# A change to a kernel

A Trainium2 kernel in Tile. Each change is traced through the code before it is run; then its result is given, and at the end why.

## The inputs

From the reference program:

~~~python
kernel_name = 'mk_gnn_resnorm_d4_gnn_r16_9bc49c'
~~~

The reference program's inputs, by name, type and shape:

~~~text
x: float32 [3125, 128]
src: int32 [50000]
dst: int32 [50000]
edge_attr_128: float32 [50000, 128]
edge_weight: float32 [50000]
L0_gnn_W1: float32 [128, 128]
L0_gnn_b1: float32 [128]
L0_gnn_W2: float32 [128, 128]
L0_gnn_b2: float32 [128]
L0_gnn_W3: float32 [128, 128]
L0_gnn_b3: float32 [128]
L1_gnn_weight_l: float32 [128, 128]
L1_gnn_weight_r: float32 [128, 128]
L1_gnn_att: float32 [1, 4, 32]
L1_gnn_bias: float32 [128]
L2_gnn_W_f: float32 [384, 128]
L2_gnn_b_f: float32 [128]
L2_gnn_W_s: float32 [384, 128]
L2_gnn_b_s: float32 [128]
L3_gnn_conv_W: float32 [10, 128, 128]
L3_gnn_conv_b: float32 [10, 128]
L3_gnn_ln_g: float32 [10, 128]
L3_gnn_ln_b: float32 [10, 128]
L3_gnn_res_W: float32 [128, 128]
L3_gnn_res_b: float32 [128]
L3_gnn_res_g: float32 [128]
L3_gnn_res_beta: float32 [128]
~~~

## The kernel

This version passes the check below. Parts that the changes do not touch are left out, as marked.

~~~python
import math
from contextlib import ExitStack
import concourse.bass as bass
import concourse.tile as tile
from concourse import mybir
from concourse._compat import with_exitstack
from concourse.masks import make_identity
F32 = mybir.dt.float32
I32 = mybir.dt.int32
BF16 = mybir.dt.bfloat16
AF = mybir.ActivationFunctionType
OP = mybir.AluOpType
AX = mybir.AxisListType
PSUM = bass.MemoryType.PSUM
DRAM = bass.MemoryType.DRAM
P = 128
D = 128
KC = 4
G = KC * P
ROWS = 7
BW = 464
CK = 5
LATE = 6
SC = 14
BLOCKS = ((0, 4), (4, 4), (8, 3), (11, 3))
SE = SC * P
NEAR = 40
SPAN = SC + 2 * NEAR
HEADS, HD = 4, 32
# ... lines 30 to 37 left out
def tile_gnn_stack(ctx: ExitStack, tc: tile.TileContext, a: dict, out: bass.AP):
    nc = tc.nc
    N = out.shape[0]
# ... lines 41 to 48 left out
    const = ctx.enter_context(tc.tile_pool(name="const", bufs=1))
    keep = ctx.enter_context(tc.tile_pool(name="keep", bufs=1))
    dram = ctx.enter_context(tc.tile_pool(name="dram", bufs=1, space=DRAM))
# ... lines 52 to 59 left out
    iota_f = const.tile([P, P], F32, name="iota_f")
    nc.gpsimd.iota(iota_f, pattern=[[1, P]], base=0, channel_multiplier=0,
# ... lines 62 to 89 left out
        tc.add_manual_dep(ins.ins, before.ins.name, ORDER, reason="their order")
# ... lines 91 to 102 left out
    def after_writers(ins, table):
        for w in writers.get(table.name, ()):
            tc.add_manual_dep(ins.ins, w.ins.name, SYNC, reason="rows that it may have written")
        return ins
    def scatter(table, index, cols, values, add):
        group = []
        for j, c in enumerate(cols):
# ... lines 110 to 112 left out
            for w in group:
                tc.declare_no_dep(s.ins, w.ins, reason="other rows of the table")
# ... lines 115 to 128 left out
    NS = NCH // SC
# ... lines 130 to 132 left out
    iota_p = const.tile([P, 1], F32, name="iota_p")
    nc.gpsimd.iota(iota_p, pattern=[[0, 1]], base=0, channel_multiplier=1,
                   allow_small_or_imprecise_dtypes=True)
    def stretches():
        dst = a["dst_r"]
        with (
            tc.tile_pool(name="sorted", bufs=1) as one,
            tc.tile_pool(name="sorted_ps", bufs=1, space=PSUM) as ps,
        ):
# ... lines 142 to 163 left out
            nc.vector.tensor_tensor(scr, run[:, :NCH], run[:, NEAR:], op=OP.is_equal)
# ... lines 165 to 175 left out
    def build():
        with (
            tc.tile_pool(name="build1", bufs=1) as b1,
            tc.tile_pool(name="build2", bufs=2) as b2,
            tc.tile_pool(name="build3", bufs=4) as b3,
            tc.tile_pool(name="build_ps", bufs=1, space=PSUM) as bps,
        ):
# ... lines 183 to 202 left out
            for g in range(NG):
                c0 = g * KC
                drow, srow, wrow = edge_rows(b2, g, held, ("dst_r", "src_r", "ew_r"))
                krow = b2.tile([P, G], F32, name="krow")
                nc.vector.scalar_tensor_tensor(krow, srow, float(NP), drow, op0=OP.mult, op1=OP.add)
                total = b3.tile([P, KC], F32, name="total")
                before = b3.tile([P, KC], F32, name="before")
                for j in range(KC):
                    kc = key[:, c0 + j:c0 + j + 1]
                    n = (j + 1) * P
                    scr = b2.tile([P, G], F32, name="scr")
                    nc.vector.scalar_tensor_tensor(scr[:, :G - j * P], krow[:, j * P:], kc, wrow[:, j * P:],
                                                   op0=OP.is_equal, op1=OP.mult,
                                                   accum_out=total[:, j:j + 1])
                    scr = b2.tile([P, G], F32, name="scr")
                    nc.vector.scalar_tensor_tensor(scr[:, :n], krow[:, :n], kc, earlier[:, G - n:],
                                                   op0=OP.is_equal, op1=OP.mult,
                                                   accum_out=before[:, j:j + 1])
                    scr = b2.tile([P, G], F32, name="scr")
                    nc.vector.scalar_tensor_tensor(scr[:, :n], drow[:, :n], dst_f[:, c0 + j:c0 + j + 1],
                                                   earlier[:, G - n:], op0=OP.is_equal, op1=OP.mult,
                                                   accum_out=before_d[:, c0 + j:c0 + j + 1])
                sp = b3.tile([P, KC], F32, name="sp")
                nc.vector.scalar_tensor_tensor(sp, before, 0.5, key_d[:, c0:c0 + KC],
                                               op0=OP.is_gt, op1=OP.mult)
                at = b3.tile([P, KC], I32, name="at")
                nc.vector.tensor_add(at, sp, key[:, c0:c0 + KC])
                scatter(adj, at, range(KC), lambda j: total[:, j:j + 1], True)
                ohl = b2.tile([P, KC, P], F32, name="ohl")
                nc.vector.tensor_tensor(ohl, iota_f[:, None, :].to_broadcast([P, KC, P]),
                                        lo[:, c0:c0 + KC, None].to_broadcast([P, KC, P]), op=OP.is_equal)
                nc.vector.tensor_mul(ohl, ohl, ew_c[:, c0:c0 + KC, None].to_broadcast([P, KC, P]))
                ohh = b2.tile([P, KC, NT], F32, name="ohh")
                nc.vector.tensor_tensor(ohh, iota_f[:, None, :NT].to_broadcast([P, KC, NT]),
                                        hi[:, c0:c0 + KC, None].to_broadcast([P, KC, NT]), op=OP.is_equal)
# ... lines 238 to 252 left out
    def norm_factors(pool, u, name):
        mv = pool.tile([P, NT, 2], F32, name=name + "_mv")
        for t in range(NT):
            st = pool.tile([P, 6], F32, name=name + "_st", bufs=4)
            nc.vector.bn_stats(st, u[:, t, :])
            nc.vector.bn_aggr(mv[:, t, :], st)
# ... lines 259 to 270 left out
    def bc(v, n):
        return v[:, None, :].to_broadcast([P, n, v.shape[-1]])
    def scaled(to, of, t0, t1):
        nc.vector.tensor_mul(to[:, t0:t1, :], of[:, t0:t1, :],
                             dinv[:, t0:t1, None].to_broadcast([P, t1 - t0, D]))
# ... lines 276 to 285 left out
    class Convolutions:
# ... lines 287 to 303 left out
        def finish(self):
            if self.late:
                self.late()
                self.late = None
        def __call__(self, xs, w, done):
            for b in range(NBK):
                c0, c1 = b * BW, min(N, b * BW + BW)
                acc = self.ps.tile([P, 512], F32, name="acc", bufs=3)
                for t in range(NT):
# ... lines 313 to 316 left out
                    nc.tensor.matmul(acc[:, :c1 - c0], xs[:, t, :], k[:, t % CK, :c1 - c0],
                                     start=(t == 0), stop=(t == NT - 1))
                    if t == LATE:
                        self.finish()
                if b % 2:
                    nc.vector.tensor_copy(self.aggT[:, c0:c1], acc[:, :c1 - c0])
                else:
                    nc.scalar.activation(self.aggT[:, c0:c1], acc[:, :c1 - c0], AF.Copy)
                def late(t0=c0 // P, t1=NT if c1 == N else c1 // P):
# ... lines 326 to 331 left out
    def dinv_rows(t0, t1):
        return dinv[:, t0:t1, None].to_broadcast([P, t1 - t0, D])
    def times_dinv_plus(to, sums, bias, t0, t1):
        for t in range(t0, t1):
            nc.vector.scalar_tensor_tensor(to[:, t - t0, :], sums[:, t - t0, :], dinv[:, t:t + 1], bias,
                                           op0=OP.mult, op1=OP.add)
    def norm(rows, v, n):
        mv = rows.tile([P, 4, 2], F32, name="mv")
        for t in range(n):
            st = rows.tile([P, 6], F32, name="st", bufs=4)
            nc.vector.bn_stats(st, v[:, t, :])
            nc.vector.bn_aggr(mv[:, t, :], st)
        rs = rows.tile([P, 4], F32, name="rs")
# ... lines 345 to 352 left out
    def l0():
        with (
            tc.tile_pool(name="l0", bufs=1) as one,
            tc.tile_pool(name="l0_rows", bufs=3) as rows,
            tc.tile_pool(name="l0_adj", bufs=4) as stream,
            tc.tile_pool(name="l0_ps", bufs=1, space=PSUM) as ps,
        ):
# ... lines 360 to 368 left out
            for i in range(3):
                def done(sums, t0, t1, i=i):
                    v = rows.tile([P, 4, D], F32, name="v")[:, :t1 - t0, :]
# ... lines 372 to 375 left out
                    else:
                        nc.vector.scalar_tensor_tensor(v, v, 0.0, x[:, t0:t1, :], op0=OP.max, op1=OP.add)
                        mv, rs = norm(rows, v, t1 - t0)
                        subtract_scale(x[:, t0:t1, :], v, mv, rs, t1 - t0)
                conv(conv.xs[i % 2], ws[i], done)
            conv.finish()
    def l1():
        with (
            tc.tile_pool(name="l1", bufs=1) as one,
            tc.tile_pool(name="l1_rows", bufs=2) as two,
            tc.tile_pool(name="l1_ahead", bufs=3) as ahead,
        ):
# ... lines 388 to 393 left out
            nc.sync.dma_start(table[:NP, :].rearrange("(t p) d -> p t d", p=P),
                              empty[:, None, :].to_broadcast([P, NT, SW]))
# ... lines 396 to 399 left out
            bias = row_bcast(one, a["L1_gnn_bias"], D, "bias")
            with tc.tile_pool(name="l1_ps0", bufs=2, space=PSUM) as ps:
# ... lines 402 to 409 left out
            with (
                tc.tile_pool(name="l1_ps_e", bufs=1, space=PSUM) as ps_e,
                tc.tile_pool(name="l1_ps_s", bufs=2, space=PSUM) as ps_s,
            ):
                held = {}
                for g in range(NG):
                    c0 = g * KC
                    drow, = edge_rows(two, g, held, ("dst_r",))
                    z = ahead.tile([P, KC, D], F32, name="z")
                    xj = ahead.tile([P, KC, D], F32, name="xj")
                    for j in range(KC):
                        gather(z[:, j, :], left, dst_i, c0 + j)
                        gather(xj[:, j, :], right, src_i, c0 + j)
                    same = two.tile([P, KC, G], F32, name="same")
                    other = two.tile([P, KC, G], F32, name="other")
                    for j in range(KC):
                        nc.vector.tensor_scalar(same[:, j, :], drow, dst_f[:, c0 + j:c0 + j + 1], None,
                                                op0=OP.is_equal)
                        nc.scalar.activation(other[:, j, :], same[:, j, :], AF.Copy, bias=-BIG, scale=BIG)
                    nc.vector.tensor_add(z, z, xj)
# ... lines 430 to 435 left out
                    for h in range(HEADS):
                        for j in range(KC):
                            i = j * HEADS + h
                            nc.tensor.transpose(erow[:, h, j * P:(j + 1) * P],
                                                e[:, i:i + 1].to_broadcast([P, P]), ident)
# ... lines 441 to 452 left out
                    nc.vector.tensor_mul(msg[:, :, :HD], xj.rearrange("p k (h d) -> p (k h) d", d=HD),
                                         w[:, :, None].to_broadcast([P, KC * HEADS, HD]))
                    nc.vector.tensor_copy(msg[:, :, HD:], w[:, :, None])
                    sums = ps_s.tile([P, KC, 256], F32, name="sums")
# ... lines 457 to 462 left out
                    for j in range(KC):
                        gather(old[:, j, :], table, dst_i, c0 + j)
# ... lines 465 to 473 left out
                    nc.vector.tensor_mul(part, sums[:, :, :HEADS * HB].rearrange("p k (h d) -> p k h d", d=HB),
                                         f[:, 1, :, :, None].to_broadcast([P, KC, HEADS, HB]))
                    o4 = old[:, :, :HEADS * HB].rearrange("p k (h d) -> p k h d", d=HB)
                    nc.vector.tensor_mul(o4, o4, f[:, 0, :, :, None].to_broadcast([P, KC, HEADS, HB]))
                    nc.vector.tensor_add(new[:, :, :HEADS * HB], old[:, :, :HEADS * HB],
                                         part.rearrange("p k h d -> p k (h d)"))
                    scatter(table, dst_w, range(c0, c0 + KC), lambda j: new[:, j, :], False)
# ... lines 481 to 487 left out
            nc.vector.tensor_mul(u.rearrange("p t (h d) -> p t h d", d=HD), f4[:, :, :, :HD],
                                 den[:, :, :, None].to_broadcast([P, NT, HEADS, HD]))
            nc.vector.tensor_add(u, u, bc(bias, NT))
            nc.vector.tensor_add(u, u, x)
            layernorm_x(one, u)
    def l2():
        with (
            tc.tile_pool(name="l2", bufs=1) as one,
            tc.tile_pool(name="l2_rows", bufs=2) as two,
            tc.tile_pool(name="l2_ahead", bufs=3) as ahead,
        ):
# ... lines 499 to 503 left out
            nc.sync.dma_start(agg.rearrange("(t p) d -> p t d", p=P),
                              zero[:, None, :].to_broadcast([P, NT + KC, D]))
# ... lines 506 to 512 left out
            with tc.tile_pool(name="l2_ps0", bufs=2, space=PSUM) as ps:
# ... lines 514 to 522 left out
            with (
                tc.tile_pool(name="l2_ps_z", bufs=2, space=PSUM) as ps_z,
                tc.tile_pool(name="l2_ps_s", bufs=2, space=PSUM) as ps_s,
            ):
                held = {}
                eaT = None
                for g in range(NG):
                    c0 = g * KC
                    drow, = edge_rows(two, g, held, ("dst_r",))
                    if g % ROWS == 0:
                        n = min(ROWS, NG - g) * G
                        eaT = two.tile([D, ROWS * G], F32, name="eaT")
                        nc.sync.dma_start(eaT[:, :n], a["ea_t"][:, g * G:g * G + n])
                    e0 = (g % ROWS) * G
                    z = ahead.tile([P, KC, 2 * D], F32, name="z")
                    zj = ahead.tile([P, KC, 2 * D], F32, name="zj")
                    for j in range(KC):
                        gather(z[:, j, :], to_dst, dst_i, c0 + j)
                        gather(zj[:, j, :], to_src, src_i, c0 + j)
                    same = two.tile([P, KC, G], F32, name="same")
                    for j in range(KC):
                        nc.vector.tensor_scalar(same[:, j, :], drow, dst_f[:, c0 + j:c0 + j + 1], None,
                                                op0=OP.is_equal)
                    pz = ps_z.tile([P, KC, 2 * D], F32, name="pz")
                    for j in range(KC):
                        nc.tensor.matmul(pz[:, j, :], eaT[:, e0 + j * P:e0 + (j + 1) * P],
                                         w2[:, 2].rearrange("k s d -> k (s d)"), start=True, stop=True)
                    nc.vector.tensor_add(z, z, zj)
                    nc.vector.tensor_add(z, z, pz)
                    gate = two.tile([P, KC, D], F32, name="gate")
                    nc.scalar.activation(gate, z[:, :, :D], AF.Sigmoid)
                    core = two.tile([P, KC, D], F32, name="core")
                    nc.scalar.activation(core, z[:, :, D:], AF.Abs)
                    nc.scalar.activation(core, core, AF.Exp, scale=-1.0)
                    nc.scalar.activation(core, core, AF.Ln, bias=1.0)
                    nc.vector.scalar_tensor_tensor(core, z[:, :, D:], 0.0, core, op0=OP.max, op1=OP.add)
                    msg = two.tile([P, KC, D], F32, name="msg")
                    nc.vector.tensor_mul(msg, gate, core)
                    sums = ps_s.tile([P, KC, D], F32, name="sums")
# ... lines 562 to 565 left out
                    add = ahead.tile([P, KC, D], F32, name="add")
                    nc.vector.tensor_copy(add, sums)
                    scatter(agg, dst_w, range(c0, c0 + KC), lambda j: add[:, j, :], True)
# ... lines 569 to 572 left out
    def moments(pool, t, ve, ac, eps):
        st = pool.tile([P, 6], F32, name="st")
        ve.bn_stats(st, t["u"])
        t["mv"] = mv = pool.tile([P, 2], F32, name="mv")
        ve.bn_aggr(mv, st)
        t["rs"] = rs = pool.tile([P, 3], F32, name="rs")
        ac.activation(rs[:, 1:2], mv[:, 1:2], AF.Ln, bias=eps)
        ac.activation(rs[:, 0:1], rs[:, 1:2], AF.Exp, scale=-0.5)
# ... lines 581 to 598 left out
    def window_shifts(pool):
        apart = pool.tile([P, P], F32, name="apart")
        nc.vector.tensor_scalar(apart, iota_f, iota_p, -1.0, op0=OP.subtract, op1=OP.mult)
# ... lines 602 to 605 left out
    def l1_sorted():
        with (
            tc.tile_pool(name="s1", bufs=1) as one,
            tc.tile_pool(name="s1_rows", bufs=2) as two,
            tc.tile_pool(name="s1_ahead", bufs=3) as ahead,
        ):
# ... lines 612 to 649 left out
            nc.vector.tensor_tensor(dl.rearrange("p (s c) -> p s c", c=SC), order,
                                    first_f[:, :NS, None].to_broadcast([P, NS, SC]), op=OP.subtract)
# ... lines 652 to 660 left out
            bias = row_bcast(one, a["L1_gnn_bias"], D, "bias")
            eps = one.tile([P, 1], F32, name="eps")
            nc.vector.memset(eps, EPS)
            apart, step = window_shifts(one)
            with tc.tile_pool(name="s1_ps0", bufs=2, space=PSUM) as ps:
                for q in range(0, NCH, P):
                    n = min(P, NCH - q)
                    pl = ps.tile([P, P], F32, name="pl")
                    nc.tensor.transpose(pl[:n, :], dl[:, q:q + n], ident)
                    lrow = two.tile([P, P], BF16, name="lrow")
                    nc.vector.tensor_copy(lrow[:n, :], pl[:n, :])
                    nc.sync.dma_start(local[q:q + n, :], lrow[:n, :])
                xT = transposed_x(one, ps)
                for t in range(NT):
                    pp = ps.tile([P, 2 * D], F32, name="pp")
                    nc.tensor.matmul(pp, xT[:, t * P:(t + 1) * P], wlr, start=True, stop=True)
                    h = two.tile([P, 2 * D], F32, name="h")
                    nc.vector.tensor_copy(h, pp)
                    parts = two.tile([P, 3, D], BF16, name="parts")
                    evict = three_parts(parts, h[:, :D])
                    nc.sync.dma_start(left[t * P:(t + 1) * P], parts)
                    nc.sync.dma_start(right[t * P:(t + 1) * P, :], h[:, D:])
# ... lines 683 to 694 stand in the diff
                    t["first"] = first_of(s)
                    t["hl"] = two.tile([P, 3, D], BF16, name="hl")
                    sp.dma_start(t["hl"], left[bass.ds(t["first"], P)])
                    t["drow"] = two.tile([P, SE], BF16, name="drow")
                    sp.dma_start(t["drow"], bass.AP(tensor=local.tensor, offset=local.offset + s * SE,
                                                    ap=[[0, P], [1, SE]]))
                    t["xj"] = one.tile([P, SC, D], F32, name="xj", bufs=5)
                    for c in range(SC):
                        gather(t["xj"][:, c, :], right, src_o, s * SC + c)
                    t["pe"] = ps_e.tile([P, SC * HEADS], F32, name="pe")
                def select(s):
                    t = st[s]
                    t["of_node"] = two.tile([P, SE], BF16, name="of_node")
# ... lines 708 to 714 stand in the diff
                    for c in range(n):
                        pe_.matmul(zT[:, c * P:(c + 1) * P], t["xj"][:, c0 + c, :], ident,
                                   start=False, stop=(c == n - 1))
                    t["leaky", b] = leaky = ahead.tile([D, 4 * P], F32, name="leaky")
                    ac.activation(leaky[:, :n * P], zT[:, :n * P], AF.Copy, scale=SLOPE)
# ... lines 720 to 726 stand in the diff
                    for c in range(n):
                        i = (c0 + c) * HEADS
                        pe_.matmul(t["pe"][:, i:i + HEADS], leaky[:, c * P:(c + 1) * P], att,
                                   start=True, stop=True)
                def keep_logits(s):
                    t = st[s]
                    t["e"] = e = ahead.tile([P, HEADS, SC], F32, name="e", bufs=4)
                    ve.tensor_copy(e, t["pe"].rearrange("p (c h) -> p h c", h=HEADS))
                    sp.dma_start(logits[:, NEAR + s * SE:NEAR + (s + 1) * SE].rearrange(
                        "h (p c) -> p h c", c=SC), e)
                def neighbours(s):
                    t = st[s]
                    t["xw"] = two.tile([P, D], F32, name="xw")
                    sp.dma_start(t["xw"], before[bass.ds(t["first"], P)])
                    t["near"] = two.tile([P, HEADS, SPAN], F32, name="near")
                    sp.dma_start(t["near"], bass.AP(
                        tensor=logits.tensor, offset=logits.offset + s * SE,
                        ap=[[SC, P], [2 * NEAR + NCH * P, HEADS], [1, SPAN]]))
                def place(s, b):
                    t, (c0, n) = st[s], BLOCKS[b]
# ... lines 747 to 753 stand in the diff
                    up = two.tile([P, HEADS, NEAR + SC], F32, name="up")
                    down = two.tile([P, HEADS, NEAR + SC], F32, name="down")
                    for h in range(HEADS):
                        ve.tensor_tensor_scan(up[:, h, :], fresh[:, s, :NEAR + SC],
                                              t["near"][:, h, :NEAR + SC], -BIG, op0=OP.add, op1=OP.max)
                        ve.tensor_tensor_scan(
                            down[:, h, ::-1], fresh[:, s, NEAR + 1:SPAN + 1][:, ::-1],
                            t["near"][:, h, NEAR:][:, ::-1], -BIG, op0=OP.add, op1=OP.max)
# ... lines 762 to 768 stand in the diff
                    if b == 0:
                        t["msg"] = two.tile([P, SC * HEADS, HB], F32, name="msg")
                    msg = t["msg"][:, c0 * HEADS:(c0 + n) * HEADS, :]
                    wf = t["w"][:, c0:c0 + n, :].rearrange("p c h -> p (c h)")[:, :, None]
                    ve.tensor_mul(msg[:, :, :HD],
                                  t["xj"][:, c0:c0 + n, :].rearrange("p c (h d) -> p (c h) d", d=HD),
                                  wf.to_broadcast([P, n * HEADS, HD]))
                    ve.tensor_copy(msg[:, :, HD:], wf)
                def carry(s):
                    t = st[s]
                    if s:
                        t["shift"] = shift = two.tile([P, P], F32, name="shift")
                        ve.tensor_scalar(shift, apart, step[:, s:s + 1], None, op0=OP.is_equal)
                def add_up(s):
                    t = st[s]
                    t["sums"] = sums = ps_s.tile([P, HEADS * HB], F32, name="sums")
                    for c in range(SC):
                        pe_.matmul(sums, t["of_edge"][:, c, :], t["msg"][:, c * HEADS:(c + 1) * HEADS, :],
                                   start=(c == 0), stop=(s == 0 and c == SC - 1))
                    if s:
                        pe_.matmul(sums, t["shift"], st[s - 1]["agg"], start=False, stop=True)
                def rows(s):
                    t = st[s]
                    t["agg"] = agg = two.tile([P, HEADS * HB], F32, name="agg")
                    ve.tensor_copy(agg, t["sums"])
                    by_head = agg.rearrange("p (h d) -> p h d", d=HB)
                    den = two.tile([P, HEADS], F32, name="den")
                    ve.tensor_scalar_max(den, by_head[:, :, HD], 1e-16)
                    ve.reciprocal(den, den)
                    t["u"] = u = two.tile([P, D], F32, name="u")
                    ve.tensor_mul(u.rearrange("p (h d) -> p h d", d=HD), by_head[:, :, :HD],
                                  den[:, :, None].to_broadcast([P, HEADS, HD]))
                    ve.tensor_add(t["xw"], t["xw"], bias)
                    ve.tensor_add(u, u, t["xw"])
                    moments(two, t, ve, ac, eps)
# ... lines 804 to 846 stand in the diff
            tc.tile_pool(name="s2", bufs=1) as one,
            tc.tile_pool(name="s2_rows", bufs=2) as two,
            tc.tile_pool(name="s2_ahead", bufs=3) as ahead,
        ):
            to_dst = dram.tile([NP + P, 3, 2 * D], BF16, name="s2_to_dst")
            to_src = dram.tile([NP, 2 * D], F32, name="s2_to_src")
            before = dram.tile([NP + P, D], F32, name="s2_before")
            after = dram.tile([NP + P, D], F32, name="s2_after")
            local = dram.tile([NCH * P], BF16, name="s2_local")
            dl = one.tile([P, NCH], F32, name="dl")
            nc.vector.tensor_tensor(dl.rearrange("p (s c) -> p s c", c=SC),
                                    dst_f.rearrange("p (s c) -> p s c", c=SC),
                                    first_f[:, :NS, None].to_broadcast([P, NS, SC]), op=OP.subtract)
            order = one.tile([P, NS, SC], I32, name="order")
            v = a["dst_r"]
            nc.sync.dma_start(order, bass.AP(tensor=v.tensor, offset=v.offset,
                                             ap=[[SC, P], [SE, NS], [1, SC]]))
            lrow = one.tile([P, NS, SC], BF16, name="lrow")
            nc.vector.tensor_tensor(lrow, order, first_f[:, :NS, None].to_broadcast([P, NS, SC]),
# ... lines 866 to 877 left out
                nc.scalar.dma_start(w2[:, :, s, :], a[name].rearrange("(r k) d -> k r d", k=D))
            b2 = one.tile([P, 2, D], F32, name="b2")
            for s, name in enumerate(("L2_gnn_b_f", "L2_gnn_b_s")):
                v = a[name]
                nc.scalar.dma_start(b2[:, s, :], bass.AP(tensor=v.tensor, offset=v.offset, ap=[[0, P], [1, D]]))
            eps = one.tile([P, 1], F32, name="eps")
            nc.vector.memset(eps, EPS)
            apart, step = window_shifts(one)
            with tc.tile_pool(name="s2_ps0", bufs=2, space=PSUM) as ps:
                xT = transposed_x(one, ps)
                for t in range(NT):
                    pp = ps.tile([P, 2, 2, D], F32, name="pp")
                    nc.tensor.matmul(pp, xT[:, t * P:(t + 1) * P], w2[:, :2], start=True, stop=True)
                    h = two.tile([P, 2, 2, D], F32, name="h")
                    nc.vector.tensor_add(h[:, 0], pp[:, 0], b2)
                    nc.scalar.activation(h[:, 1], pp[:, 1], AF.Copy)
                    parts = two.tile([P, 3, 2, D], BF16, name="parts")
                    evict = three_parts(parts, h[:, 0])
                    nc.sync.dma_start(to_src[t * P:(t + 1) * P, :].rearrange("p (s d) -> p s d", d=D), h[:, 1])
# ... lines 897 to 908 stand in the diff
                    t = st[s]
                    t["first"] = first_of(s)
                    t["td"] = two.tile([P, 3, 2 * D], BF16, name="td")
                    sp.dma_start(t["td"], to_dst[bass.ds(t["first"], P)])
                    t["xw"] = two.tile([P, D], F32, name="xw")
                    sp.dma_start(t["xw"], before[bass.ds(t["first"], P)])
                    t["zj"] = ahead.tile([P, SC, 2 * D], F32, name="zj")
                    for j in range(SC):
                        gather(t["zj"][:, j, :], to_src, src_i, s * SC + j)
# ... lines 918 to 934 stand in the diff
                        pe_.matmul(pz[:, j, :], eaT[:, e], w2[:, 2].rearrange("k s d -> k (s d)"),
                                   start=True, stop=False)
                        for i in range(3):
                            pe_.matmul(pz[:, j, :], of_node[:, e], t["td"][:, i, :],
                                       start=False, stop=(i == 2))
# ... lines 940 to 975 stand in the diff
                        ve.tensor_scalar(shift, apart, step[:, s:s + 1], None, op0=OP.is_equal)
                def add_up(s):
                    t = st[s]
                    t["sums"] = sums = ps_s.tile([P, D], F32, name="sums")
                    for j in range(SC):
                        pe_.matmul(sums, t["of_edge"][:, j, :], t["msg"][:, j, :], start=(j == 0),
                                   stop=(s == 0 and j == SC - 1))
                    if s:
                        pe_.matmul(sums, t["shift"], st[s - 1]["agg"], start=False, stop=True)
                def rows(s):
                    t = st[s]
                    t["agg"] = agg = two.tile([P, D], F32, name="agg")
                    ve.tensor_copy(agg, t["sums"])
                    t["u"] = u = two.tile([P, D], F32, name="u")
                    ve.scalar_tensor_tensor(u, t["xw"], 2.0, agg, op0=OP.mult, op1=OP.add)
                    moments(two, t, ve, ac, eps)
                def finish(s):
                    sp.dma_start(after[bass.ds(st[s]["first"], P)], normalized(two, st[s], ve))
# ... lines 994 to 1026 stand in the diff
            tc.tile_pool(name="l3", bufs=1) as one,
            tc.tile_pool(name="l3_rows", bufs=2) as rows,
            tc.tile_pool(name="l3_adj", bufs=3) as stream,
            tc.tile_pool(name="l3_ps", bufs=1, space=PSUM) as ps,
        ):
            conv = Convolutions(one, stream, ps, 10)
            wc = one.tile([D, L3, D], F32, name="wc")
            nc.scalar.dma_start(wc, a["L3_gnn_conv_W"].rearrange("l k d -> k l d"))
            wr = one.tile([D, D], F32, name="wr")
            nc.scalar.dma_start(wr, a["L3_gnn_res_W"])
            def three_rows(names):
                t = rows.tile([P, 3, D], F32, name="three", bufs=3)
                for i, v in enumerate(names):
                    nc.sync.dma_start(t[:, i, :], bass.AP(tensor=v.tensor, offset=v.offset, ap=[[0, P], [1, D]]))
                return [t[:, i, :] for i in range(3)]
            def norm_gelu(v, gain, beta, n):
                mv, rs = norm(rows, v, n)
                subtract_scale(v, v, mv, rs, n)
                nc.vector.tensor_mul(v, v, bc(gain, n))
# ... lines 1046 to 1050 left out
            for b in range(NB):
# ... lines 1052 to 1055 left out
                xT = rows.tile([P, 4, P], F32, name="xT")
# ... lines 1057 to 1060 left out
                v = rows.tile([P, 4, D], F32, name="v")[:, :t1 - t0, :]
# ... lines 1062 to 1064 left out
            for i in range(L3):
                bias, gain, beta = three_rows([a[f"L3_gnn_{n}"][i] for n in ("conv_b", "ln_g", "ln_b")])
                def done(sums, t0, t1, i=i, bias=bias, gain=gain, beta=beta):
                    n = t1 - t0
                    v = rows.tile([P, 4, D], F32, name="v")[:, :n, :]
                    times_dinv_plus(v, sums, bias, t0, t1)
# ... lines 1071 to 1075 left out
                    mv, rs = norm(rows, v, n)
                    y = rows.tile([P, 4, D], F32, name="y")
# ... lines 1078 to 1082 left out
            conv.finish()
# ... lines 1084 to 1096 left out
def kernel(**inputs):
# ... lines 1098 to 1104 left out
    src, dst, ew, ea = (given.pop(k) for k in ("src", "dst", "edge_weight", "edge_attr_128"))
# ... lines 1106 to 1124 left out
~~~

## The check

Each version is built for the chip and then run in the instruction-level simulator with its race detector on. The run must end, and the outputs must be finite and agree with the reference within bounds. A version can fail by a data race, a semaphore race, a deadlock, NaN or inf, wrong values, a read of memory that it has not written, or a refusal by the build. The simulator fills memory that was never written with NaN and refuses most reads of bytes that still belong to an earlier tile. Tile gives a tile its slot at its first write; tiles of one tag take their slots in the order in which the code first writes them, while other ready work may be reordered; a deadlock over slots is found when the kernel is built. The race detector takes semaphore waits and drains, with what follows from them, as order. Queue order serves between TensorE's matmuls and transposes, except in the row-tile case below; on another engine it does not order a compute instruction's write after an earlier compute instruction's read, whatever the distance. It also counts as data races, when nothing orders them, two engines on one PSUM bank and 32-partition quadrant, reads included; two matmuls from different row tiles of one tiling mode into one bank and quadrant; and two Pool instructions in which different Q7 cores both read or both write the same 16 partitions, the cores being counted from each operand's start partition. A wait on an engine's compute instruction covers its earlier compute instructions. Most reads of SBUF or PSUM bytes last written under another tensor's name are refused, padding included.

## Change 1, to the kernel above

~~~diff
--- before.py
+++ after.py
@@ -683,12 +683,15 @@
             with (
                 tc.tile_pool(name="s1_ps_z", bufs=3, space=PSUM) as ps_z,
                 tc.tile_pool(name="s1_ps_e", bufs=2, space=PSUM) as ps_e,
-                tc.tile_pool(name="s1_ps_s", bufs=2, space=PSUM) as ps_s,
+                tc.tile_pool(name="s1_ps_s", bufs=1, space=PSUM) as ps_s,
+                tc.tile_pool(name="s1_ps_w", bufs=1, space=PSUM) as ps_w,
             ):
                 tables = nc.scalar.preload_act_table_set("natural_log_exp_and_others")
                 follow(tables, evict)
                 pe_, ve, ac, sp = map(InOrder, (nc.tensor, nc.vector, nc.scalar, nc.sync))
                 ac.last = tables
+                iota_ps = ps_w.tile([P, P], F32, name="iota_ps")
+                ve.tensor_copy(iota_ps, iota_f)
                 st = [{} for _ in range(NS)]
                 def load(s):
                     t = st[s]
@@ -708,7 +711,7 @@
                     ve.tensor_scalar(t["of_node"], t["drow"], iota_p, None, op0=OP.is_equal)
                 def inputs(s, b):
                     t, (c0, n) = st[s], BLOCKS[b]
-                    t["zT"] = zT = ps_z.tile([D, 4 * P], F32, name="zT")
+                    t["zT", b] = zT = ps_z.tile([D, 4 * P], F32, name="zT")
                     for i in range(3):
                         pe_.matmul(zT[:, :n * P], t["hl"][:, i, :], t["of_node"][:, c0 * P:(c0 + n) * P],
                                    start=(i == 0), stop=False)
@@ -720,7 +723,7 @@
                 def positive(s, b):
                     t, n = st[s], BLOCKS[b][1]
                     leaky = t["leaky", b]
-                    ve.tensor_max(leaky[:, :n * P], t["zT"][:, :n * P], leaky[:, :n * P])
+                    ve.tensor_max(leaky[:, :n * P], t.pop(("zT", b))[:, :n * P], leaky[:, :n * P])
                 def logit(s, b):
                     t, (c0, n) = st[s], BLOCKS[b]
                     leaky = t.pop(("leaky", b))
@@ -747,7 +750,7 @@
                     if b == 0:
                         t["of_edge"] = two.tile([P, SC, P], F32, name="of_edge")
                     ve.tensor_tensor(
-                        t["of_edge"][:, c0:c0 + n, :], iota_f[:, None, :].to_broadcast([P, n, P]),
+                        t["of_edge"][:, c0:c0 + n, :], iota_ps[:, None, :].to_broadcast([P, n, P]),
                         dl[:, s * SC + c0:s * SC + c0 + n, None].to_broadcast([P, n, P]), op=OP.is_equal)
                 def weights(s):
                     t = st[s]
@@ -762,7 +765,7 @@
                     top = two.tile([P, HEADS, SC], F32, name="top")
                     ve.tensor_max(top, up[:, :, NEAR:], down[:, :, :SC])
                     ve.tensor_sub(top, t["e"], top)
-                    t["w"] = w = two.tile([P, SC, HEADS], F32, name="w")
+                    t["w"] = w = ps_w.tile([P, SC, HEADS], F32, name="w")
                     ac.activation(w.rearrange("p c h -> p h c"), top, AF.Exp)
                 def messages(s, b):
                     t, (c0, n) = st[s], BLOCKS[b]
@@ -804,43 +807,42 @@
                 def finish(s):
                     sp.dma_start(after[bass.ds(st[s]["first"], P)], normalized(two, st[s], ve))
                     st[s] = {"agg": st[s]["agg"]}
+                NK = len(BLOCKS)
                 load(0)
                 select(0)
                 for s in range(NS + 4):
-                    for b in range(len(BLOCKS)):
+                    for b in range(NK):
                         if b == 0 and s + 1 < NS:
                             load(s + 1)
                         if s < NS:
                             inputs(s, b)
-                        if b == 0 and 0 <= s - 1 < NS:
-                            logit(s - 1, len(BLOCKS) - 1)
-                            keep_logits(s - 1)
-                        if b and s < NS:
-                            logit(s, b - 1)
+                        r, q = divmod(s * NK + b - 2, NK)
+                        if 0 <= r < NS:
+                            logit(r, q)
+                        if b == 0 and 0 <= s - 2 < NS:
+                            neighbours(s - 2)
+                            for q in range(NK):
+                                place(s - 2, q)
+                            carry(s - 2)
                         if b == 0 and 0 <= s - 3 < NS:
                             add_up(s - 3)
-                        if b == 1 and 0 <= s - 2 < NS:
-                            neighbours(s - 2)
-                        if b == 1 and 0 <= s - 3 < NS:
-                            rows(s - 3)
-                        if b == 2 and 0 <= s - 3 < NS:
-                            finish(s - 3)
-                        if b == 2 and 0 <= s - 2 < NS:
-                            weights(s - 2)
+                        if b == 1:
+                            if 0 <= s - 1 < NS:
+                                keep_logits(s - 1)
+                            if 0 <= s - 3 < NS:
+                                rows(s - 3)
+                            if s + 1 < NS:
+                                select(s + 1)
+                        if b == 2:
+                            if 0 <= s - 2 < NS:
+                                weights(s - 2)
+                            if 0 <= s - 3 < NS:
+                                finish(s - 3)
+                        if b == 3 and 0 <= s - 2 < NS:
+                            for q in range(NK):
+                                messages(s - 2, q)
                         if s < NS:
                             positive(s, b)
-                        if b < 3 and 0 <= s - 2 < NS:
-                            place(s - 2, b)
-                        if b == 3 and 0 <= s - 2 < NS:
-                            messages(s - 2, 0)
-                            place(s - 2, 3)
-                            messages(s - 2, 1)
-                            carry(s - 2)
-                            messages(s - 2, 2)
-                        if b == 3 and s + 1 < NS:
-                            select(s + 1)
-                        if b == 3 and 0 <= s - 2 < NS:
-                            messages(s - 2, 3)
             nc.sync.dma_start(x, after[:NP].rearrange("(t p) d -> p t d", p=P))
     def l2_sorted():
         with (
@@ -897,12 +899,14 @@
                     nc.sync.dma_start(to_dst[t * P:(t + 1) * P].rearrange("p i (s d) -> p i s d", d=D), parts)
             with (
                 tc.tile_pool(name="s2_ps_z", bufs=3, space=PSUM) as ps_z,
-                tc.tile_pool(name="s2_ps_s", bufs=2, space=PSUM) as ps_s,
+                tc.tile_pool(name="s2_ps_s", bufs=1, space=PSUM) as ps_s,
             ):
                 tables = nc.scalar.preload_act_table_set("natural_log_exp_and_others")
                 follow(tables, evict)
                 pe_, ve, ac, sp = map(InOrder, (nc.tensor, nc.vector, nc.scalar, nc.sync))
                 ac.last = tables
+                iota_ps = ps_s.tile([P, P], F32, name="iota_ps")
+                ve.tensor_copy(iota_ps, iota_f)
                 st = [{} for _ in range(NS)]
                 NK = len(BLOCKS)
                 def load(s):
@@ -918,17 +922,19 @@
                 def load_block(s, b):
                     t, (j0, n) = st[s], BLOCKS[b]
                     e0 = s * SE + j0 * P
-                    t["eaT", b] = eaT = ahead.tile([D, 4 * P], F32, name="eaT", bufs=5)
+                    t["eaT", b] = eaT = ahead.tile([D, 4 * P], F32, name="eaT", bufs=6)
                     sp.dma_start(eaT[:, :n * P], a["ea_t"][:, e0:e0 + n * P])
-                    t["drow", b] = drow = ahead.tile([P, 4 * P], BF16, name="drow", bufs=5)
+                    t["drow", b] = drow = ahead.tile([P, 4 * P], BF16, name="drow", bufs=6)
                     sp.dma_start(drow[:, :n * P], bass.AP(
                         tensor=local.tensor, offset=local.offset + e0, ap=[[0, P], [1, n * P]]))
+                def select(s, b):
+                    t, n = st[s], BLOCKS[b][1]
+                    t["of_node", b] = of_node = ahead.tile([P, 4 * P], BF16, name="of_node", bufs=4)
+                    ve.tensor_scalar(of_node[:, :n * P], t.pop(("drow", b))[:, :n * P], iota_p, None,
+                                     op0=OP.is_equal)
                 def products(s, b):
                     t, n = st[s], BLOCKS[b][1]
-                    of_node = ahead.tile([P, 4 * P], BF16, name="of_node")
-                    ve.tensor_scalar(of_node[:, :n * P], t.pop(("drow", b))[:, :n * P], iota_p, None,
-                                     op0=OP.is_equal)
-                    eaT = t.pop(("eaT", b))
+                    of_node, eaT = t.pop(("of_node", b)), t.pop(("eaT", b))
                     t["pz", b] = pz = ps_z.tile([P, 4, 2 * D], F32, name="pz")
                     for j in range(n):
                         e = slice(j * P, (j + 1) * P)
@@ -940,36 +946,35 @@
                 def soften(s, b):
                     t, (j0, n) = st[s], BLOCKS[b]
                     t["z", b] = z = ahead.tile([P, 4, 2 * D], F32, name="z")
-                    ve.tensor_add(z[:, :n], t.pop(("pz", b))[:, :n], t["zj"][:, j0:j0 + n])
+                    ve.tensor_add(z[:, :n], t["pz", b][:, :n], t["zj"][:, j0:j0 + n])
                     t["soft", b] = soft = ahead.tile([P, 4, 2 * D], F32, name="soft")
                     ac.activation(soft[:, :n], z[:, :n], AF.Abs)
                 def soften_more(s, b):
                     n = BLOCKS[b][1]
-                    soft = st[s]["soft", b]
+                    soft = st[s].pop(("soft", b))
                     ac.activation(soft[:, :n], soft[:, :n], AF.Exp, scale=-1.0)
-                    ac.activation(soft[:, :n], soft[:, :n], AF.Ln, bias=1.0)
+                    ac.activation(st[s]["pz", b][:, :n], soft[:, :n], AF.Ln, bias=1.0)
                 def gate_core(s, b):
                     t, n = st[s], BLOCKS[b][1]
-                    z, soft = t.pop(("z", b)), t.pop(("soft", b))
+                    z, soft = t.pop(("z", b)), t["pz", b]
                     t["gate", b] = gate = ahead.tile([P, 4, D], F32, name="gate")
                     ve.scalar_tensor_tensor(gate[:, :n], z[:, :n, :D], 0.0, soft[:, :n, :D],
                                             op0=OP.min, op1=OP.subtract)
                     ac.activation(gate[:, :n], gate[:, :n], AF.Exp)
-                    t["core", b] = core = ahead.tile([P, 4, D], F32, name="core")
-                    ve.scalar_tensor_tensor(core[:, :n], z[:, :n, D:], 0.0, soft[:, :n, D:],
+                    ve.scalar_tensor_tensor(soft[:, :n, D:], z[:, :n, D:], 0.0, soft[:, :n, D:],
                                             op0=OP.max, op1=OP.add)
                 def messages(s, b):
                     t, (j0, n) = st[s], BLOCKS[b]
                     if b == 0:
                         t["msg"] = two.tile([P, SC, D], F32, name="msg")
                     ve.tensor_mul(t["msg"][:, j0:j0 + n], t.pop(("gate", b))[:, :n],
-                                  t.pop(("core", b))[:, :n])
+                                  t.pop(("pz", b))[:, :n, D:])
                 def place(s, b):
                     t, (j0, n) = st[s], BLOCKS[b]
                     if b == 0:
                         t["of_edge"] = two.tile([P, SC, P], F32, name="of_edge")
                     ve.tensor_tensor(
-                        t["of_edge"][:, j0:j0 + n, :], iota_f[:, None, :].to_broadcast([P, n, P]),
+                        t["of_edge"][:, j0:j0 + n, :], iota_ps[:, None, :].to_broadcast([P, n, P]),
                         dl[:, s * SC + j0:s * SC + j0 + n, None].to_broadcast([P, n, P]), op=OP.is_equal)
                     if b == 3 and s:
                         t["shift"] = shift = two.tile([P, P], F32, name="shift")
@@ -994,33 +999,37 @@
                     st[s] = {"agg": st[s]["agg"]}
                 steps = [(s, b) for s in range(NS) for b in range(NK)]
                 load(0)
-                for k in range(3):
+                for k in range(4):
                     load_block(*steps[k])
+                for k in range(2):
+                    select(*steps[k])
                 products(0, 0)
                 for k in range(len(steps) + NK):
                     s, b = divmod(k, NK)
-                    if k + 3 < len(steps):
-                        load_block(*steps[k + 3])
+                    if k + 4 < len(steps):
+                        load_block(*steps[k + 4])
                     if b == 1 and s + 1 < NS:
                         load(s + 1)
                     if k + 1 < len(steps):
                         products(*steps[k + 1])
+                    if b == 1 and s:
+                        add_up(s - 1)
                     if k < len(steps):
                         soften(s, b)
                     if 0 <= k - 1 < len(steps):
                         gate_core(*steps[k - 1])
                     if k < len(steps):
                         soften_more(s, b)
+                    if k + 2 < len(steps):
+                        select(*steps[k + 2])
+                    if s < NS:
+                        place(s, b)
                     if 0 <= k - 1 < len(steps):
                         messages(*steps[k - 1])
-                    if b == 1 and s:
-                        add_up(s - 1)
                     if b == 2 and s:
                         rows(s - 1)
                     if b == 3 and s:
                         finish(s - 1)
-                    if s < NS:
-                        place(s, b)
             nc.sync.dma_start(x, after[:NP].rearrange("(t p) d -> p t d", p=P))
     def l3():
         with (
~~~

### Trace

1. Hunks in order.
- s1 pools: `s1_ps_s` drops to 1 buffer, `s1_ps_w` is new and holds `iota_ps` and `w`.
- `zT` is keyed by block, and `positive` pops it.
- `place` reads `iota_ps` in place of `iota_f`. `w` moves to PSUM.
- The s1 schedule is rewritten: logits lag two blocks; `neighbours`, all four `place` calls and `carry` go to b == 0; `keep_logits` and `select` go to b == 1; all messages go to b == 3.
- s2: `sums` gets 1 buffer beside a new `iota_ps`; `eaT` and `drow` get 6 buffers, `of_node` gets 4 and its own `select`.
- s2: Ln writes back into `pz`, and `core` disappears into its upper half.
- s2 schedule: loads run four ahead, selects two ahead, `add_up` and `place` move earlier.

2. PSUM room. In s1, `zT` is 512 fp32, one bank, times 3; `pe` is 56 fp32, one bank, times 2; `sums` takes 1; `iota_ps` 1; `w` 1. That is 8 of 8. In s2, `pz` is 4 x 256 x 4 = 4096 bytes, two banks, times 3 = 6; `sums` 1 and `iota_ps` 1 again give 8. The earlier `s1_ps0` and `s2_ps0` blocks end before these pools open. Both fit.

3. Operand rules. VectorE may take one tensor input from PSUM, and its PSUM writes must be 4-byte (the Trainium skill, PSUM page). `place` has `iota_ps` in PSUM and `dl` in SBUF. s1 messages have `xj` in SBUF and `wf` in PSUM. `gate_core` has `z` in SBUF and `soft` in PSUM. s2 messages have `gate` in SBUF and `pz` in PSUM. All outputs into PSUM are F32, and no GpSimd instruction or DMA touches the new PSUM tiles: `sp.dma_start` in `keep_logits` reads `e`, which stays in SBUF. Legal.

4. Does ScalarE writing into `pz` disturb a later accumulation? The reuse of a slot begins with `start=True` for each j, and each j finishes its group before the next j starts in the same bank. The data is overwritten and the bits are cleared, so this closes.

5. s2 slots. At trip k, `products(k+1)` needs the slot of block k-2. `pz` k-2 is last read by `messages(k-2)`, called in trip k-1, which is earlier in every engine's order. k = 0 takes the second slot; k = 2 takes slot 0 again, after `messages(0)` in trip 1; the last trips only drain. `eaT`: block k+4 is loaded before `products(k+1)`, so blocks k+1 to k+4 are live, 4 of 6. `of_node`: `select(k+2)` comes after `products(k+1)`, within 4 slots. `add_up(s-1)` at b == 1 follows `messages(s-1, 3)`, which ran at trip 4s with b == 0. `rows(s-1)` at b == 2 frees `sums` before the next `add_up`. s2 SBUF shrinks: +2 KiB `eaT`, +1 KiB `drow`, +1 KiB `of_node`, -6 KiB `core`. No cycle shows.

6. s1 logits. In trip (s, b), `divmod(4s + b - 2, 4)`: trip (0, 2) gives logit(0, 0), trip (1, 0) gives logit(0, 2), trip (1, 1) gives logit(0, 3). `keep_logits(0)` stands in trip (1, 1) after that call, so `pe` is complete. At the end, trip (NS, 1) gives logit(NS-1, 3) and `keep_logits(NS-1)`. `leaky` has 3 slots: `inputs` k reuses the slot of k-3, whose logit ran in trip k-1. `positive(k-2)` is earlier too.

7. Other s1 slots. `of_node` has two: `select(s+1)` at b == 1 takes the slot of s-1, whose inputs are over. `xj` is live from s-2 to s+1, 4 of 5. `of_edge` and `shift` for s-2 reuse the slots of s-4, whose `add_up` came in trip s-1. `w` has one slot: `weights(s-2)` at b == 2, read at b == 3, rewritten one full trip later. `sums` is copied by `rows(s-3)` at b == 1 before the next `add_up`.

8. The DRAM tile `logits`. Who writes what `neighbours` reads? The writer is `logits[:, NEAR + s * SE:NEAR + (s + 1) * SE]`, with SE = 1792 and NEAR = 40: for stretch s, columns s*1792 + 40 to s*1792 + 1831. The reader has offset `s * SE`, `[SC, P]` and `[1, SPAN]` with SPAN = 94: the last partition reads from s*1792 + 127*14 = s*1792 + 1778 to s*1792 + 1871. Columns 1832 to 1871 are the first 40 logits of stretch s+1. So `neighbours(s)` needs `keep_logits(s+1)`.

9. Where do they stand? Before the change, trip s ran `keep_logits(s - 1)` at b == 0 and `neighbours(s - 2)` at b == 1: writer first. Now `neighbours(s - 2)` is under `if b == 0` and `keep_logits(s - 1)` under `if b == 1`. In trip s = 2, b = 0, `neighbours(0)` reads columns 0 to 1871, but only `keep_logits(0)` has run (trip 1). Columns 1832 to 1871 are written by `keep_logits(1)` in trip 2, b = 1. Even logit(1, 3) is issued only at trip 2, b = 1. A middle trip s = 5 has the same gap: `neighbours(3)` before `keep_logits(4)`. Only the last stretch, in trip NS+1, has no later stretch to await.

10. Can the scheduler repair it? Both DMAs go through `sp`, an `InOrder` wrapper, and dependencies follow the order in the code. The later write is a write after read and waits for the read; nothing makes the read wait. So it is an ordered stale read, not a race, and no cycle.

11. What do the bytes hold? The `logits` tile and any prefill stand in lines 612 to 649, which are left out. The printed code writes the interior only in `keep_logits`. Without a full prefill these columns have never been written. Partitions 125 to 127 are affected (125*14 + 53 = 1803, past 1791). The `down` scan runs backwards from column 93, so it starts on these values. Had the whole tile been prefilled, the maxima of a node straddling two stretches would differ between its edges and give wrong weights.

12. Weighing. Capacity, operand legality and slots close. The decisive fault is `neighbours(s - 2)` ahead of `keep_logits(s - 1)`, certain on every schedule from trip 2 on. The forecast is a read of `logits` bytes that were never written, met at the first `neighbours` DMA; NaN found on the way is the second form, wrong values the third.

Verdict before the run: it reads memory that it has not written, or goes out of bounds (chance of passing: 4 in 100).

### Result

The version produced NaN or inf.

~~~text
NonfiniteError: s1_logits_6630 has 312 nan elements, 0.6482712765957447%
~~~

## Trying a fix

Steps 8 and 9 found this fault. Of the `near` read's 128 x 4 x 94 = 48128 elements, partitions 125, 126 and 127 take 12, 26 and 40 from columns 1832 to 1871; times four heads, that is the 312 NaN. The read must follow `keep_logits(s - 1)`.

~~~diff
--- before.py
+++ after.py
@@ -821,5 +821,4 @@
                             logit(r, q)
                         if b == 0 and 0 <= s - 2 < NS:
-                            neighbours(s - 2)
                             for q in range(NK):
                                 place(s - 2, q)
@@ -830,4 +829,6 @@
                             if 0 <= s - 1 < NS:
                                 keep_logits(s - 1)
+                            if 0 <= s - 2 < NS:
+                                neighbours(s - 2)
                             if 0 <= s - 3 < NS:
                                 rows(s - 3)
~~~

At b == 1 the logits of stretch s - 1 are complete and stored before `neighbours(s - 2)` reads them, and `weights(s - 2)` follows at b == 2. `place` and `carry` use neither `near` nor `xw`. The two slots of `xw` and `near` still suffice, since stretch s - 4 ended a trip earlier. PSUM stays at 8 banks. The remaining risk is a second fault in the new PSUM tiles or in the s2 schedule, which has not yet run. Chance of passing: 88 in 100.

The patched version passed the check.

The run confirms that the read after `keep_logits(s - 1)` closes the fault, and that the new PSUM tiles and the s2 schedule hid no second one; the patched version was not run on a chip. The patch cures the fault and gives up one block step between `neighbours(s - 2)` and `weights(s - 2)`. `place` and `carry` stay at b == 0. The read could also stand at b == 2, ahead of `weights(s - 2)`.

## Why change 1 failed

The rule comes from the code: the last partitions of stretch s need the first logits of stretch s + 1, and dependencies follow the code's order, so a later write cannot feed an earlier read. The original kernel was protected by `keep_logits(s - 1)` at b == 0 and `neighbours(s - 2)` at b == 1.

A chip would be harmed too (not run): the maxima would use whatever DRAM held there, so edges of one node in two stretches could get weights scaled differently.

The trace in hindsight. The forecast was right about the fault and the bytes, but the verdict named the unwritten read as the form, and the result was NaN. Steps 8 and 9 decided it, and both hold.

Step 12 expected the unwritten read to be reported first and called NaN "the second form"; the checker reported those same bytes as NaN at the read. Step 11 left the prefill open. The count alone does not settle it, since partitions 0 to 2 read columns 0 to 39 in 40, 26 and 12 places, which also makes 312 over four heads. The original and the patched version read that left margin too and pass, so it was clean, and the NaN stood in the columns past stretch 0, which no finite prefill covered. The patched version passed, which agrees with steps 2 to 7: they found capacity, operands and slots in order.

To carry over. When a software pipeline is rescheduled and a stage reads a halo beyond its own stretch, compute the read's first and last columns, find which stretches write them, and check that each of these writes comes before the read in the code's order, in the same trip or an earlier one.
